# A change to a kernel

A Trainium2 kernel in raw Bass. Each change is traced through the code before it is run; then its result is given, and at the end why.

## The inputs

The reference program's inputs, by name, type and shape:

~~~text
L0_attn_x: float32 [4, 2048, 512]
L0_attn_wq: float32 [512, 512]
L0_attn_wk: float32 [512, 512]
L0_attn_wv: float32 [512, 512]
L0_attn_wo: float32 [512, 512]
L0_ffn_W_r: float32 [512, 512]
L0_ffn_W_k: float32 [512, 512]
L0_ffn_W_v: float32 [512, 512]
L0_ffn_mu_r: float32 [512]
L0_ffn_mu_k: float32 [512]
~~~

## The kernel

This version passes the check below. Parts that the changes do not touch are left out, as marked.

~~~python
from contextlib import ExitStack
import numpy as np
import concourse.bass as bass
from concourse import mybir
F32 = mybir.dt.float32
F32R = mybir.dt.float32r
ALU = mybir.AluOpType
ACT = mybir.ActivationFunctionType
AX_X = mybir.AxisListType.X
P = 128
C = 512
KB = C // P
H = 16
D = C // H
HG = P // D
G = H // HG
UNROLL = 4
T = 512
J = T // P
LN_EPS = 1e-5
DEN_EPS = 1e-6
class BlockNorm:
    def __init__(self, ctx, nc, sem):
        def sb(name, shape):
            return ctx.enter_context(nc.sbuf_tensor(name, shape, F32))
        self.nc = nc
        self.eye = sb("eye_sb", [P, P])
        self.power, self.epsilon, self.three_halves = sb("power", [P, J]), sb("epsilon", [P, J]), sb("three_halves", [P, J])
        self.x1 = [sb(f"x1_sb{i}", [P, J, C]) for i in range(2)]
        self.stats, self.mean_var = sb("f_stats", [P, J, 6]), sb("f_mean_var", [P, J, 2])
        self.rstd, self.xn = sb("f_rstd", [P, 4, J]), sb("f_xn", [P, J, C])
        self.x1_loaded = [sem(f"x1_loaded{i}") for i in range(2)]
        self.stats_done, self.meanvar_ready = sem("f_stats_done"), sem("f_meanvar_ready")
        self.rstd_step, self.rstd_ready, self.xn_ready = sem("f_rstd_step"), sem("f_rstd_ready"), sem("f_xn_ready")
    def statistics(self, dve, slot, loads):
        dve.wait_ge(self.x1_loaded[slot], loads)
        for j in range(J):
            last = self.nc.vector.bn_stats(self.stats[:, j, :], self.x1[slot][:, j, :])
        last.then_inc(self.stats_done, 1)
    def mean_and_variance(self):
        for j in range(J):
            last = self.nc.vector.bn_aggr(self.mean_var[:, j, :], self.stats[:, j, :])
        last.then_inc(self.meanvar_ready, 1)
    def normalize(self, dve, slot, count):
        dve.wait_ge(self.rstd_ready, count)
        for j in range(J):
            last = self.nc.vector.tensor_scalar(self.xn[:, j, :], self.x1[slot][:, j, :], self.mean_var[:, j, 0:1],
                                                self.rstd[:, 3, j:j + 1], ALU.subtract, ALU.mult)
        last.then_inc(self.xn_ready, 1)
    def inverse_deviation(self, pool, count):
        pool.wait_ge(self.meanvar_ready, count)
        inverse_square_root(self.nc, pool, self.mean_var[:, :, 1], [self.rstd[:, i, :] for i in range(4)],
                            self.power[:], self.epsilon[:], self.three_halves[:], self.rstd_step, self.rstd_ready, count)
def inverse_square_root(nc, pool, variance, columns, power, epsilon, three_halves, step, done, count):
    var, y, t, result = columns
    nc.gpsimd.tensor_tensor(var, variance, epsilon, ALU.add).then_inc(step, 1)
    pool.wait_ge(step, 6 * count - 5)
    nc.gpsimd.tensor_tensor(y, var, power, ALU.pow).then_inc(step, 1)
    pool.wait_ge(step, 6 * count - 4)
    nc.gpsimd.tensor_tensor(t, y, y, ALU.mult).then_inc(step, 1)
    pool.wait_ge(step, 6 * count - 3)
    nc.gpsimd.tensor_tensor(t, t, var, ALU.mult).then_inc(step, 1)
    pool.wait_ge(step, 6 * count - 2)
    nc.gpsimd.tensor_tensor(t, t, power, ALU.mult).then_inc(step, 1)
    pool.wait_ge(step, 6 * count - 1)
    nc.gpsimd.tensor_tensor(t, t, three_halves, ALU.add).then_inc(step, 1)
    pool.wait_ge(step, 6 * count)
    nc.gpsimd.tensor_tensor(result, t, y, ALU.mult).then_inc(done, 1)
def attention_phase(nc, sem, norm, x, wq, wk, wv, wo, tables, mask, tri, eye, x1_dram, ffn_raw, ffn_w):
    B, L, _ = x.shape
# ... lines 71 to 77 left out
    with ExitStack() as ctx:
        def sb(name, shape, dt=F32):
            return ctx.enter_context(nc.sbuf_tensor(name, shape, dt))
        def bank(name):
            return ctx.enter_context(nc.psum_tensor(name, [P, 512], F32))
# ... lines 83 to 85 left out
        WK, WQ, WV, WO = range(4)
# ... lines 87 to 90 left out
        zeros_r = sb("zeros_r", [P, C], F32R)
        x_sb = [sb(f"x_sb{u}", [P, C]) for u in range(UNROLL)]
        stats = [sb(f"stats{u}", [P, 6]) for u in range(2)]
        mean_var = [sb(f"mean_var{u}", [P, 2]) for u in range(2)]
        rstd = [sb(f"rstd{u}", [P, 4]) for u in range(2)]
        xn = sb("xn", [P, C])
        xnT_hi = [sb(f"xnT_hi{u}", [P, KB, P], F32R) for u in range(2)]
        xnT_lo = [sb(f"xnT_lo{u}", [P, KB, P], F32R) for u in range(2)]
        k_cos, k_sin, k_sum = sb("k_cos", [P, C]), sb("k_sin", [P, C]), sb("k_sum", [P, C])
        q_cos, q_sin, q_sum = sb("q_cos", [P, C]), sb("q_sin", [P, C]), sb("q_sum", [P, C])
        k_nat = [sb(f"k_nat{u}", [P, C]) for u in range(2)]
        k_hi, k_lo = sb("k_hi", [P, C], F32R), sb("k_lo", [P, C], F32R)
        q_nat, q_norm, v_nat = sb("q_nat", [P, C]), sb("q_norm", [P, C]), sb("v_nat", [P, C])
        prod = sb("prod", [P, C])
        den = sb("den", [P, 3, H])
        kT_hi, kT_lo = sb("kT_hi", [P, G, P], F32R), sb("kT_lo", [P, G, P], F32R)
        qT = sb("qT", [P, G, P])
        qx_hi, qx_lo = sb("qx_hi", [P, G, HG, P], F32R), sb("qx_lo", [P, G, HG, P], F32R)
        probs = sb("probs", [P, G, HG * P])
        state = sb("state", [P, G, P])
        oT_hi, oT_lo = sb("oT_hi", [P, G, P], F32R), sb("oT_lo", [P, G, P], F32R)
        bank0, bank1, bank2, bank3 = bank("bank0"), bank("bank1"), bank("bank2"), bank("bank3")
        bank4, bank5, kcum, kv = bank("bank4"), bank("bank5"), bank("kcum"), bank("kv")
        xnT_ps, outT_ps = bank0, bank0
        attn_ps = bank1
        kT_ps, qT_ps = bank2, bank5
        k_ps, v_ps, q_ps = bank3, bank3, bank4
        score_ps = [bank0, bank1, bank2, bank5]
        consts_loaded, table_loaded, ffn_loaded = sem("consts_loaded"), sem("table_loaded"), sem("ffn_loaded")
        w_loaded = [sem(f"w_loaded{i}") for i in range(4)]
        w_hi_ready, w_lo_ready = sem("w_hi_ready"), sem("w_lo_ready")
        tri_ready, consts_set, zeros_set = sem("tri_ready"), sem("consts_set"), sem("zeros_set")
        x_loaded = [sem(f"x_loaded{u}") for u in range(UNROLL)]
        x1_stored = [sem(f"x1_stored{u}") for u in range(UNROLL)]
        stats_done, meanvar_ready, rstd_ready = sem("stats_done"), sem("meanvar_ready"), sem("rstd_ready")
        rstd_step = sem("rstd_step")
        xn_ready = sem("xn_ready")
        xnT_in_psum, xnT_hi_ready, xnT_ready = sem("xnT_in_psum"), sem("xnT_hi_ready"), sem("xnT_ready")
        k_in_psum, q_in_psum, v_in_psum = sem("k_in_psum"), sem("q_in_psum"), sem("v_in_psum")
        k_rotated, q_rotated = sem("k_rotated"), sem("q_rotated")
        k_summed, q_summed = sem("k_summed"), sem("q_summed")
        k_ready, k_hi_ready, k_split, k_split_used = sem("k_ready"), sem("k_hi_ready"), sem("k_split"), sem("k_split_used")
        q_ready, v_ready = sem("q_ready"), sem("v_ready")
        kcum_ready, kcum_used = sem("kcum_ready"), sem("kcum_used")
        den_summed, den_guarded, den_inverted, q_normed = sem("den_summed"), sem("den_guarded"), sem("den_inverted"), sem("q_normed")
        kT_in_psum, kT_hi_ready, kT_ready = sem("kT_in_psum"), sem("kT_hi_ready"), sem("kT_ready")
        qT_in_psum, qx_ready = sem("qT_in_psum"), sem("qx_ready")
        qx_hi_ready = [sem(f"qx_hi_ready{q}") for q in range(HG)]
        kv_ready, state_ready = sem("kv_ready"), sem("state_ready")
        scores_ready = [sem(f"scores_ready{g}") for g in range(G)]
        scores_free = [sem(f"scores_free{g}") for g in range(G)]
        outT_in_psum, oT_hi_ready, oT_ready = sem("outT_in_psum"), sem("oT_hi_ready"), sem("oT_ready")
        attn_ready, x1_ready = sem("attn_ready"), sem("x1_ready")
        block = ctx.enter_context(nc.Block())
        def heads(ap):
            return ap.rearrange("p (h d) -> p h d", d=D)
        raw = [ffn_raw[0][:, :, :], ffn_raw[1][:, :, :], ffn_raw[2][:, :, :], probs[:, :, :]]
        def split3(psum, lhs_hi, lhs_lo, rhs_hi, rhs_lo, start, stop):
            nc.tensor.matmul(psum, lhs_hi, rhs_hi, start=start, stop=False)
            nc.tensor.matmul(psum, lhs_lo, rhs_hi, start=False, stop=False)
            return nc.tensor.matmul(psum, lhs_hi, rhs_lo, start=False, stop=stop)
        @block.sync
        def _(sp):
            for u in range(2):
                sp.dma_start(x_sb[u][:], x_tiles[u, :, :]).then_inc(x_loaded[u], 16)
            sp.dma_start(raw[WK], w_dram[WK].rearrange("(k p) n -> p k n", p=P)).then_inc(w_loaded[WK], 16)
            for dst, src in ((eye_sb, eye), (tri_sb, tri), (mask_sb, mask)):
# ... lines 158 to 168 left out
            def store(tile, turn, u):
                sp.wait_ge(x1_ready, tile + 2)
                sp.dma_start(x1_tiles[bass.ds(tile, 1), :, :].rearrange("o p c -> (o p) c"),
                             x_sb[u][:]).then_inc(x1_stored[u], 16)
                sp.wait_ge(x1_stored[u], 16 * turn + 16)
            def turns(first, last):
                with sp.Fori(first, last) as turn:
                    for u in range(UNROLL):
                        tile = turn * UNROLL + u
                        store(tile, turn, u)
                        sp.dma_start(x_sb[u][:], x_tiles[bass.ds(tile + UNROLL, 1), :, :].rearrange("o p c -> (o p) c")).then_inc(x_loaded[u], 16)
            turns(0, inner)
            for i in range(2):
                sp.dma_start(norm.x1[i][:, :, :], x1_blocks[i, :, :, :]).then_inc(norm.x1_loaded[i], 16)
            turns(inner, tiles // UNROLL - 1)
            for u in range(UNROLL):
                store(tiles - UNROLL + u, tiles // UNROLL - 1, u)
                if u < 2:
                    sp.dma_start(x_sb[u][:], x_tiles[u, :, :]).then_inc(x_loaded[u], 16)
            for u in range(2):
                sp.wait_ge(x_loaded[u], 16 * (tiles // UNROLL) + 16)
            sp.wait_ge(ffn_loaded, 48)
        @block.tensor
        def _(pe):
            def transpose_xn():
                for k in range(KB):
                    last = nc.tensor.transpose(xnT_ps[:, k * P:(k + 1) * P], xn[:, k * P:(k + 1) * P], eye_sb[:])
                last.then_inc(xnT_in_psum, 1)
            def project(psum, slot, w, blocks=range(KB)):
                for k in blocks:
                    last = split3(psum[:], xnT_hi[slot][:, k, :], xnT_lo[slot][:, k, :],
                                  w_hi[w][:, k, :], w_lo[w][:, k, :], k == 0, k == KB - 1)
                return last
            def step(tile, u):
                ahead, here = (u + 1) % 2, u % 2
                pe.wait_ge(k_ready, tile + 1)
                pe.wait_ge(scores_free[2], tile + 1)
                for g in range(G):
                    last = nc.tensor.transpose(kT_ps[:, g * P:(g + 1) * P], k_nat[here][:, g * P:(g + 1) * P], eye_sb[:])
                last.then_inc(kT_in_psum, 1)
                pe.wait_ge(k_split, tile + 1)
                nc.tensor.matmul(kcum[:], tri_r[:, 0:P], k_hi[:], start=False, stop=False, skip_group_check=True)
                nc.tensor.matmul(kcum[:], tri_r[:, 0:P], k_lo[:], start=False, stop=True,
                                 skip_group_check=True).then_inc(kcum_ready, 1)
                pe.wait_ge(xnT_ready, tile + 2)
                pe.wait_ge(v_ready, tile + 1)
                project(k_ps, ahead, WK).then_inc(k_in_psum, 1)
                pe.wait_ge(kcum_used, tile + 1)
                nc.tensor.matmul(kcum[:], tri_r[:, P:2 * P], k_hi[:], start=False, stop=False, skip_group_check=True)
                nc.tensor.matmul(kcum[:], tri_r[:, P:2 * P], k_lo[:], start=False, stop=True,
                                 skip_group_check=True).then_inc(k_split_used, 1)
                pe.wait_ge(q_normed, tile + 1)
                pe.wait_ge(scores_free[3], tile + 1)
                for g in range(G):
                    last = nc.tensor.transpose(qT_ps[:, g * P:(g + 1) * P], q_norm[:, g * P:(g + 1) * P], eye_sb[:])
                last.then_inc(qT_in_psum, 1)
                pe.wait_ge(q_rotated, tile + 1)
                project(q_ps, ahead, WQ).then_inc(q_in_psum, 1)
                pe.wait_ge(k_rotated, tile + 2)
                project(v_ps, ahead, WV, range(KB // 2))
                pe.wait_ge(state_ready, tile + 1)
                for g in range(G):
                    for h in range(HG):
                        f = g * P + h * D
                        last = nc.tensor.matmul(kv[h * D:(h + 1) * D, g * D:(g + 1) * D], k_nat[here][:, f:f + D],
                                                v_nat[:, f:f + D], start=False, stop=True, skip_group_check=True)
                last.then_inc(kv_ready, 1)
                pe.wait_ge(kT_ready, tile + 1)
                pe.wait_ge(qx_ready, tile + 1)
                pe.wait_ge(x1_ready, tile + 1)
                for g in range(G):
                    split3(score_ps[g][:], kT_hi[:, g, :], kT_lo[:, g, :],
                           qx_hi[:, g, :, :].rearrange("p a b -> p (a b)"),
                           qx_lo[:, g, :, :].rearrange("p a b -> p (a b)"), True, True).then_inc(scores_ready[g], 1)
                pe.wait_ge(scores_free[0], tile + 2)
                for g in range(G):
                    nc.tensor.matmul(outT_ps[:, g * P:(g + 1) * P], state[:, g, :], qT[:, g, :],
                                     start=(g == 0), stop=False, skip_group_check=True)
                for g in range(G):
                    pe.wait_ge(scores_free[g], tile + 2)
                    for h in range(HG):
                        f = g * P + h * D
                        last = nc.tensor.matmul(outT_ps[h * D:(h + 1) * D, g * P:(g + 1) * P], v_nat[:, f:f + D],
                                                probs[:, g, h * P:(h + 1) * P], start=False,
                                                stop=(g == G - 1 and h == HG - 1), skip_group_check=True)
                last.then_inc(outT_in_psum, 1)
                project(v_ps, ahead, WV, range(KB // 2, KB)).then_inc(v_in_psum, 1)
                pe.wait_ge(xn_ready, tile + 3)
                pe.wait_ge(oT_ready, tile + 2)
# ... lines 258 to 278 left out
            with pe.Fori(0, B) as b:
                nc.tensor.matmul(kcum[:], zeros_r[:, 0:P], zeros_r[:], start=True, stop=True, skip_group_check=True)
                nc.tensor.matmul(kv[:], zeros_r[:, 0:P], zeros_r[:], start=True, stop=True,
                                 skip_group_check=True).then_inc(kv_ready, 1)
                with pe.Fori(0, inner) as turn:
                    for u in range(UNROLL):
                        step(b * per_batch + turn * UNROLL + u, u)
        @block.scalar
        def _(act):
            def xnT_high(slot, count):
                act.wait_ge(xnT_in_psum, count)
                nc.scalar.copy(xnT_hi[slot][:, :, :].rearrange("p k n -> p (k n)"), xnT_ps[:]).then_inc(xnT_hi_ready, 1)
            def keys(slot, count):
                act.wait_ge(k_summed, count)
                nc.scalar.activation(k_nat[slot][:], k_sum[:], ACT.Relu).then_inc(k_ready, 1)
                act.wait_ge(k_ready, count)
                nc.scalar.copy(k_hi[:], k_nat[slot][:]).then_inc(k_hi_ready, 1)
            def queries(count):
                act.wait_ge(q_summed, count)
                nc.scalar.activation(q_nat[:], q_sum[:], ACT.Relu).then_inc(q_ready, 1)
            def values(count):
                act.wait_ge(v_in_psum, count)
                nc.scalar.copy(v_nat[:], v_ps[:]).then_inc(v_ready, 1)
            def step(b, tile, u):
                act.wait_ge(kT_in_psum, tile + 1)
                nc.scalar.copy(kT_hi[:, :, :].rearrange("p g n -> p (g n)"), kT_ps[:]).then_inc(kT_hi_ready, 1)
                act.wait_ge(kv_ready, tile + b + 1)
                for q in range(HG):
                    own = slice(q * D, (q + 1) * D)
                    last = nc.scalar.copy(state[own, :, own], kv[own, 0:G * D].rearrange("p (g n) -> p g n", g=G))
                last.then_inc(state_ready, 1)
                act.wait_ge(qT_in_psum, tile + 1)
                nc.scalar.copy(qT[:, :, :].rearrange("p g n -> p (g n)"), qT_ps[:])
                for q in range(HG):
                    own = slice(q * D, (q + 1) * D)
                    nc.scalar.copy(qx_hi[own, :, q, :], qT_ps[own, :].rearrange("p (g n) -> p g n", g=G)).then_inc(qx_hi_ready[q], 1)
                act.wait_ge(k_split_used, tile + 1)
                keys((u + 1) % 2, tile + 2)
                act.wait_ge(q_normed, tile + 1)
                queries(tile + 2)
                act.wait_ge(outT_in_psum, tile + 1)
                nc.scalar.copy(oT_hi[:, :, :].rearrange("p g n -> p (g n)"), outT_ps[:]).then_inc(oT_hi_ready, 1)
                values(tile + 2)
                xnT_high(u % 2, tile + 3)
            for i in (WK, WQ, WV, WO):
                act.wait_ge(w_loaded[i], 16)
                nc.scalar.copy(w_hi[i][:, :, :], raw[i]).then_inc(w_hi_ready, 1)
                if i == WK:
                    xnT_high(0, 1)
            act.wait_ge(consts_loaded, 48)
            nc.scalar.copy(tri_r[:], tri_sb[:]).then_inc(tri_ready, 1)
            keys(0, 1)
            queries(1)
            values(1)
            xnT_high(1, 2)
            act.wait_ge(consts_set, 1)
            act.wait_ge(zeros_set, 1)
            with act.Fori(0, B) as b:
                with act.Fori(0, inner) as turn:
# ... lines 338 to 340 left out
        def _(dve):
            def normalize_stats(slot, loads):
                dve.wait_ge(x_loaded[slot], loads)
                nc.vector.bn_stats(stats[slot % 2][:], x_sb[slot][:]).then_inc(stats_done, 1)
            def mean_and_variance(slot):
                nc.vector.bn_aggr(mean_var[slot % 2][:], stats[slot % 2][:]).then_inc(meanvar_ready, 1)
            def normalize(slot, count):
                dve.wait_ge(rstd_ready, count)
                nc.vector.tensor_scalar(xn[:], x_sb[slot][:], mean_var[slot % 2][:, 0:1], rstd[slot % 2][:, 3:4],
                                        ALU.subtract, ALU.mult).then_inc(xn_ready, 1)
            def xnT_low(slot, count):
                dve.wait_ge(xnT_hi_ready, count)
                nc.vector.tensor_tensor(xnT_lo[slot][:, :, :].rearrange("p k n -> p (k n)"), xnT_ps[:],
                                        xnT_hi[slot][:, :, :].rearrange("p k n -> p (k n)").bitcast(F32),
                                        ALU.subtract).then_inc(xnT_ready, 1)
            def rotate(psum, by_cos, by_sin, position, done):
                pair = table_sb[:, bass.ds(position, 1), :] if not isinstance(position, int) else table_sb[:, position:position + 1, :]
                cos = pair[:, :, 0:D].broadcast_to([P, H, D])
                sin = pair[:, :, D:2 * D].rearrange("p o (f c) -> p o f c", c=2).broadcast_to([P, H, D // 2, 2])
                nc.vector.tensor_tensor(heads(by_cos[:]), heads(psum[:]), cos, ALU.mult)
                swapped = psum[:].rearrange("p (h f c) -> p h f c", h=H, c=2)[:, :, :, ::-1]
                nc.vector.tensor_tensor(by_sin[:].rearrange("p (h f c) -> p h f c", h=H, c=2), swapped, sin,
                                        ALU.mult).then_inc(done, 1)
            def step(turn, tile, all_turn, u):
                dve.wait_ge(q_ready, tile + 1)
                dve.wait_ge(kcum_ready, tile + 1)
                nc.vector.tensor_tensor(prod[:], q_nat[:], kcum[:], ALU.mult).then_inc(kcum_used, 1)
                dve.wait_ge(kcum_used, tile + 1)
                nc.vector.tensor_reduce(den[:, 0, :], heads(prod[:]), AX_X, ALU.add).then_inc(den_summed, 1)
                dve.wait_ge(den_summed, tile + 1)
                nc.vector.tensor_scalar_add(den[:, 1, :], den[:, 0, :], DEN_EPS).then_inc(den_guarded, 1)
                dve.wait_ge(den_guarded, tile + 1)
                nc.vector.reciprocal(den[:, 2, :], den[:, 1, :]).then_inc(den_inverted, 1)
                dve.wait_ge(den_inverted, tile + 1)
                nc.vector.tensor_tensor(heads(q_norm[:]), heads(q_nat[:]),
                                        den[:, 2, :].rearrange("p (h o) -> p h o", o=1).broadcast_to([P, H, D]),
                                        ALU.mult).then_inc(q_normed, 1)
                dve.wait_ge(kT_hi_ready, tile + 1)
                nc.vector.tensor_tensor(kT_lo[:, :, :].rearrange("p g n -> p (g n)"), kT_ps[:],
                                        kT_hi[:, :, :].rearrange("p g n -> p (g n)").bitcast(F32),
                                        ALU.subtract).then_inc(kT_ready, 1)
                dve.wait_ge(k_in_psum, tile + 2)
                dve.wait_ge(k_summed, tile + 1)
                rotate(k_ps, k_cos, k_sin, turn * UNROLL + u + 1, k_rotated)
                ahead = (u + 2) % UNROLL
                normalize_stats(ahead, 16 * all_turn + (16 if u < 2 else 32))
                dve.wait_ge(stats_done, tile + 3)
                for q in range(HG):
                    own = slice(q * D, (q + 1) * D)
                    dve.wait_ge(qx_hi_ready[q], tile + 1)
                    last = nc.vector.tensor_tensor(qx_lo[own, :, q, :], qT_ps[own, :].rearrange("p (g n) -> p g n", g=G),
                                                   qx_hi[own, :, q, :].bitcast(F32), ALU.subtract)
                last.then_inc(qx_ready, 1)
                mean_and_variance(ahead)
                dve.wait_ge(q_in_psum, tile + 2)
                dve.wait_ge(q_summed, tile + 1)
                rotate(q_ps, q_cos, q_sin, turn * UNROLL + u + 1, q_rotated)
                for g in range(G):
                    dve.wait_ge(scores_ready[g], tile + 1)
                    nc.vector.tensor_tensor(probs[:, g, :].rearrange("p (h n) -> p h n", h=HG),
                                            score_ps[g][:].rearrange("p (h n) -> p h n", h=HG),
                                            mask_sb[:].rearrange("p (o n) -> p o n", o=1).broadcast_to([P, HG, P]),
                                            ALU.mult).then_inc(scores_free[g], 1)
                normalize(ahead, tile + 3)
                dve.wait_ge(oT_hi_ready, tile + 1)
                nc.vector.tensor_tensor(oT_lo[:, :, :].rearrange("p g n -> p (g n)"), outT_ps[:],
                                        oT_hi[:, :, :].rearrange("p g n -> p (g n)").bitcast(F32),
                                        ALU.subtract).then_inc(oT_ready, 1)
                xnT_low(u % 2, tile + 3)
                dve.wait_ge(attn_ready, tile + 1)
                nc.vector.tensor_tensor(x_sb[u][:], x_sb[u][:], attn_ps[:], ALU.add).then_inc(x1_ready, 1)
            nc.vector.memset(norm.power[:], -0.5)
            nc.vector.memset(norm.epsilon[:], LN_EPS)
            nc.vector.memset(norm.three_halves[:], 1.5)
            nc.vector.memset(state[:, :, :], 0.0)
            nc.vector.memset(zeros_r[:].bitcast(F32), 0.0).then_inc(consts_set, 1)
            for u in range(2):
                normalize_stats(u, 16)
                dve.wait_ge(stats_done, u + 1)
                mean_and_variance(u)
            normalize(0, 1)
            for free in (oT_ready, x1_ready, *scores_free):
                dve.sem_inc(free, 1)
            for i in (WK, WQ, WV, WO):
                dve.wait_ge(w_hi_ready, i + 1)
                nc.vector.tensor_tensor(w_lo[i][:, :, :], raw[i], w_hi[i][:, :, :].bitcast(F32),
                                        ALU.subtract).then_inc(w_lo_ready, 1)
                if i == WK:
                    xnT_low(0, 1)
                    normalize(1, 2)
                if i == WQ:
                    dve.wait_ge(table_loaded, 16)
                    dve.wait_ge(k_in_psum, 1)
                    rotate(k_ps, k_cos, k_sin, 0, k_rotated)
            dve.wait_ge(q_in_psum, 1)
            rotate(q_ps, q_cos, q_sin, 0, q_rotated)
            xnT_low(1, 2)
            dve.wait_ge(zeros_set, 1)
            def batch(b):
                with dve.Fori(0, inner) as turn:
                    for u in range(UNROLL):
                        step(turn, b * per_batch + turn * UNROLL + u, b * inner + turn + 0, u)
            with dve.Fori(0, B - 1) as b:
                batch(b)
            norm.statistics(dve, 0, 16)
            dve.wait_ge(norm.stats_done, 1)
            norm.mean_and_variance()
            batch(B - 1)
            norm.normalize(dve, 0, 1)
        @block.gpsimd
        def _(pool):
            def inverse_deviation(slot, count):
                pool.wait_ge(meanvar_ready, count)
                inverse_square_root(nc, pool, mean_var[slot][:, 1:2], [rstd[slot][:, i:i + 1] for i in range(4)],
                                    norm.power[:, 0:1], norm.epsilon[:, 0:1], norm.three_halves[:, 0:1],
                                    rstd_step, rstd_ready, count)
            def keys(count):
                pool.wait_ge(k_rotated, count)
                nc.gpsimd.tensor_tensor(k_sum[:], k_cos[:], k_sin[:], ALU.add).then_inc(k_summed, 1)
            def queries(count):
                pool.wait_ge(q_rotated, count)
                nc.gpsimd.tensor_tensor(q_sum[:], q_cos[:], q_sin[:], ALU.add).then_inc(q_summed, 1)
            def keys_low(slot, count):
                pool.wait_ge(k_hi_ready, count)
                nc.gpsimd.tensor_tensor(k_lo[:], k_nat[slot][:], k_hi[:].bitcast(F32), ALU.subtract).then_inc(k_split, 1)
            def step(tile, u):
                pool.wait_ge(k_ready, tile + 1)
                keys(tile + 2)
                inverse_deviation(u % 2, tile + 3)
                pool.wait_ge(q_ready, tile + 1)
                queries(tile + 2)
                keys_low((u + 1) % 2, tile + 2)
            pool.wait_ge(consts_set, 1)
            inverse_deviation(0, 1)
            inverse_deviation(1, 2)
            nc.gpsimd.memset(qx_hi[:, :, :, :].bitcast(F32), 0.0)
            nc.gpsimd.memset(qx_lo[:, :, :, :].bitcast(F32), 0.0).then_inc(zeros_set, 1)
            keys(1)
            queries(1)
            keys_low(0, 1)
            def batch(b):
                with pool.Fori(0, inner) as turn:
                    for u in range(UNROLL):
                        step(b * per_batch + turn * UNROLL + u, u)
            with pool.Fori(0, B - 1) as b:
                batch(b)
            norm.inverse_deviation(pool, 1)
            batch(B - 1)
def mix_phase(nc, sem, norm, x1_dram, w_raw, mu, out, blocks_per_batch):
    N = blocks_per_batch
    blocks = x1_dram.shape[0] // T
    B = blocks // N
    x1_blocks = x1_dram.rearrange("(n j p) c -> n p j c", p=P, j=J)
    out_tiles = out.rearrange("b (n p) c -> (b n) p c", p=P)
    x1_sb, x1_loaded, xn, xn_ready = norm.x1, norm.x1_loaded, norm.xn, norm.xn_ready
    with ExitStack() as ctx:
        def sb(name, shape, dt=F32):
            return ctx.enter_context(nc.sbuf_tensor(name, shape, dt))
        WR, WK, WV = range(3)
# ... lines 500 to 514 left out
        xT_ps = [ctx.enter_context(nc.psum_tensor(f"xT_ps{i}", [P, 512], F32)) for i in range(2)]
        k_ps = [ctx.enter_context(nc.psum_tensor(f"f_k_ps{i}", [P, 512], F32)) for i in range(2)]
        xT_ps += k_ps
        r_ps = [ctx.enter_context(nc.psum_tensor(f"f_r_ps{i}", [P, 512], F32)) for i in range(2)]
        v_ps = [ctx.enter_context(nc.psum_tensor(f"f_v_ps{i}", [P, 512], F32)) for i in range(2)]
# ... lines 520 to 522 left out
        def sems(name):
            return [sem(f"{name}{i}") for i in range(4)]
# ... lines 525 to 530 left out
        block = ctx.enter_context(nc.Block())
        def split3(psum, lhs_hi, lhs_lo, rhs_hi, rhs_lo, start, stop):
            nc.tensor.matmul(psum, lhs_hi, rhs_hi, start=start, stop=False)
            nc.tensor.matmul(psum, lhs_lo, rhs_hi, start=False, stop=False)
            return nc.tensor.matmul(psum, lhs_hi, rhs_lo, start=False, stop=stop)
# ... lines 536 to 538 left out
            def store(n, j):
                sp.wait_ge(result_ready[j], n + 1 + (j >= 2))
                sp.dma_start(out_tiles[bass.ds(n * J + j, 1), :, :].rearrange("o p c -> (o p) c"), result[j % 2][:]).then_inc(stored[j], 16)
# ... lines 542 to 557 left out
            def transposes(n):
                pe.wait_ge(xn_ready, n + 1)
                for k in range(KB):
                    if k >= 2:
                        pe.wait_ge(relu_done[k], n + 1)
                    for j in range(J):
                        last = nc.tensor.transpose(xT_ps[k][:, j * P:(j + 1) * P], xn[:, j, k * P:(k + 1) * P], norm.eye[:])
                    last.then_inc(xT_in_psum[k], 1)
            def step(n):
                for m in range(KB):
                    pe.wait_ge(relu_done[(m + 2) % 4], n + 1)
                    for k in range(KB):
                        if m == 0:
                            pe.wait_ge(m_ready[1][k], n + 1)
                        last = split3(k_ps[m % 2][:], w_hi[WK][:, k, m * P:(m + 1) * P], w_lo[WK][:, k, m * P:(m + 1) * P],
                                      m_hi[1][:, k, :], m_lo[1][:, k, :], k == 0, k == KB - 1)
                    last.then_inc(k_in_psum[m], 1)
                for j in range(J):
                    tok = slice(j * P, (j + 1) * P)
                    pe.wait_ge(gate_ready[(j + 2) % 4], n + 1)
                    if j == 0:
                        pe.wait_ge(w_lo_ready, 3)
                    for k in range(KB):
                        if j == 0:
                            pe.wait_ge(m_ready[0][k], n + 1)
                        last = split3(r_ps[j % 2][:], m_hi[0][:, k, tok], m_lo[0][:, k, tok],
                                      w_hi[WR][:, k, :], w_lo[WR][:, k, :], k == 0, k == KB - 1)
                    last.then_inc(r_in_psum[j], 1)
                transposes(n + 1)
                for j in range(J):
                    tok = slice(j * P, (j + 1) * P)
                    pe.wait_ge(gated_ready[(j + 2) % 4], n + 1 + (j >= 2))
                    for k in range(KB):
                        if j == 0:
                            pe.wait_ge(ka_ready[k], n + 1 + (k >= 2))
                        last = split3(v_ps[j % 2][:], ka_hi[:, k, tok], ka_lo[:, k, tok],
                                      w_hi[WV][:, k, :], w_lo[WV][:, k, :], k == 0, k == KB - 1)
                    last.then_inc(v_in_psum[j], 1)
# ... lines 596 to 603 left out
        @block.scalar
        def _(act):
            def part_of_previous(m, k, count):
                act.wait_ge(xT_ready[k], count)
                nc.scalar.activation(part[m][k % 2][:], xT[:, k, 0:T], ACT.Copy,
                                     scale=rest_sb[:, m, k:k + 1]).then_inc(part_ready[m], 1)
            def mixed_high(m, k, count):
                act.wait_ge(mixed_ready[m], count * KB - (KB - 1 - k))
                nc.scalar.copy(m_hi[m][:, k, :], mixed[m][k % 2][:]).then_inc(m_hi_ready[m], 1)
            def gather_xT(count):
                for k in range(KB):
                    act.wait_ge(xT_in_psum[k], count)
                    act.wait_ge(carried, count)
                    nc.scalar.copy(xT[:, k, 1:T + 1], xT_ps[k][:]).then_inc(xT_ready[k], 1)
            def mix_keys(count):
                part_of_previous(1, 0, count)
                for k in range(KB):
                    if k + 1 < KB:
                        part_of_previous(1, k + 1, count)
                    mixed_high(1, k, count)
            def step(n):
                part_of_previous(0, 0, n + 1)
                for k in range(KB):
                    if k + 1 < KB:
                        part_of_previous(0, k + 1, n + 1)
                    mixed_high(0, k, n + 1)
                    act.wait_ge(k_in_psum[k], n + 1)
                    nc.scalar.activation(k_relu[k % 2][:], k_ps[k % 2][:], ACT.Relu).then_inc(relu_done[k], 1)
                    if k >= 1:
                        act.wait_ge(square_done[k - 1], n + 1)
                        nc.scalar.copy(ka_hi[:, k - 1, :], k_square[(k - 1) % 2][:]).then_inc(ka_hi_ready[k - 1], 1)
                act.wait_ge(square_done[KB - 1], n + 1)
                nc.scalar.copy(ka_hi[:, KB - 1, :], k_square[(KB - 1) % 2][:]).then_inc(ka_hi_ready[KB - 1], 1)
                for j in range(J):
                    act.wait_ge(r_in_psum[j], n + 1)
                    act.wait_ge(gated_ready[j], n + 1)
                    nc.scalar.activation(gate[:, j, :], r_ps[j % 2][:], ACT.Sigmoid).then_inc(gate_ready[j], 1)
                gather_xT(n + 2)
                mix_keys(n + 2)
            def weights_high(w):
                nc.scalar.copy(w_hi[w][:, :, :], w_raw[w][:, :, :]).then_inc(w_hi_ready, 1)
            weights_high(WK)
            gather_xT(1)
            act.wait_ge(rest_ready, 1)
            mix_keys(1)
            weights_high(WR)
# ... lines 650 to 654 left out
        def _(dve):
            def mix(m, k, count):
                dve.wait_ge(part_ready[m], count * KB - (KB - 1 - k))
                if k >= 2:
                    dve.wait_ge(m_ready[m][k - 2], count)
                nc.vector.scalar_tensor_tensor(mixed[m][k % 2][:], xT[:, k, 1:T + 1], mu_sb[:, m, k:k + 1],
                                               part[m][k % 2][:], ALU.mult, ALU.add).then_inc(mixed_ready[m], 1)
            def mixed_low(m, k, count):
                dve.wait_ge(m_hi_ready[m], count * KB - (KB - 1 - k))
                nc.vector.tensor_tensor(m_lo[m][:, k, :], mixed[m][k % 2][:], m_hi[m][:, k, :].bitcast(F32),
                                        ALU.subtract).then_inc(m_ready[m][k], 1)
            def activation_low(k, count):
                dve.wait_ge(ka_hi_ready[k], count)
                nc.vector.tensor_tensor(ka_lo[:, k, :], k_square[k % 2][:], ka_hi[:, k, :].bitcast(F32),
                                        ALU.subtract).then_inc(ka_ready[k], 1)
            def apply_gate(j, n):
                dve.wait_ge(v_in_psum[j], n + 1)
                dve.wait_ge(gate_ready[j], n + 1 + (j >= 2))
                dve.wait_ge(result_ready[(j + 2) % 4], n + 1)
                nc.vector.tensor_tensor(gated[j % 2][:], v_ps[j % 2][:], gate[:, j, :], ALU.mult).then_inc(gated_ready[j], 1)
            def step(n, i, loads):
                mix(0, 0, n + 1)
                for k in range(KB):
                    if k + 1 < KB:
                        mix(0, k + 1, n + 1)
                    mixed_low(0, k, n + 1)
                    if 1 <= k < KB - 1:
                        activation_low(k - 1, n + 1)
                slot = (i + 1) % 2
                norm.statistics(dve, slot, loads)
                activation_low(KB - 2, n + 1)
                dve.wait_ge(norm.stats_done, n + 2)
                if i + 1 < N:
                    nc.vector.tensor_copy(xT[:, :, 0:1], xT[:, :, T:T + 1]).then_inc(carried, 1)
                else:
                    nc.vector.memset(xT[:, :, 0:1], 0.0).then_inc(carried, 1)
                norm.mean_and_variance()
                activation_low(KB - 1, n + 1)
                norm.normalize(dve, slot, n + 2)
                mix(1, 0, n + 2)
                mix(1, 1, n + 2)
                mixed_low(1, 0, n + 2)
                apply_gate(0, n)
                mix(1, 2, n + 2)
                mixed_low(1, 1, n + 2)
                apply_gate(1, n)
                mix(1, 3, n + 2)
                mixed_low(1, 2, n + 2)
                mixed_low(1, 3, n + 2)
                apply_gate(2, n)
                apply_gate(3, n)
# ... lines 706 to 710 left out
            def weights_low(w, count):
                dve.wait_ge(w_hi_ready, count)
                nc.vector.tensor_tensor(w_lo[w][:, :, :], w_raw[w][:, :, :], w_hi[w][:, :, :].bitcast(F32),
                                        ALU.subtract).then_inc(w_lo_ready, 1)
            weights_low(WK, 1)
            mix(1, 0, 1)
# ... lines 717 to 726 left out
        def _(pool):
            def step(n, i):
                for m in range(KB):
                    pool.wait_ge(relu_done[m], n + 1 + (m >= 2))
                    pool.wait_ge(ka_ready[(m + 2) % 4], n + 1)
                    nc.gpsimd.tensor_tensor(k_square[m % 2][:], k_relu[m % 2][:], k_relu[m % 2][:], ALU.mult).then_inc(square_done[m], 1)
                norm.inverse_deviation(pool, n + 2)
                for j in range(J):
                    pool.wait_ge(gated_ready[j], n + 2)
                    pool.wait_ge(stored[(j + 2) % 4], n * 16 + 16)
                    nc.gpsimd.tensor_tensor(result[j % 2][:], gated[j % 2][:], x1_sb[i % 2][:, j, :], ALU.add).then_inc(result_ready[j], 1)
            for i in (2, 3):
                pool.sem_inc(ka_ready[i], 1)
# ... lines 740 to 744 left out
def layer(nc, x, wq, wk, wv, wo, w_r, w_k, w_v, mu, tables, mask, tri, eye, out):
    B, L, _ = x.shape
    x1_dram = nc.dram_tensor("x1_dram", [B * L, C], F32, kind="Internal").ap()
    with ExitStack() as ctx:
        def sem(name):
            return ctx.enter_context(nc.semaphore(name))
        ffn_raw = [ctx.enter_context(nc.sbuf_tensor(f"ffn_raw{i}", [P, KB, C], F32)) for i in range(3)]
        norm = BlockNorm(ctx, nc, sem)
        attention_phase(nc, sem, norm, x, wq, wk, wv, wo, tables, mask, tri, eye, x1_dram, ffn_raw, [w_r, w_k, w_v])
        mix_phase(nc, sem, norm, x1_dram, ffn_raw, mu, out, L // 512)
# ... lines 755 to 764 left out
    after = np.float32(1.0) - upto
    return {"tables": table, "mask": upto, "tri": np.concatenate([upto, after], axis=1),
            "eye": np.eye(P, dtype=np.float32)}
def kernel(L0_attn_x, L0_attn_wq, L0_attn_wk, L0_attn_wv, L0_attn_wo, L0_ffn_W_r, L0_ffn_W_k, L0_ffn_W_v,
# ... lines 769 to 781 left out
    ins = {name: nc.dram_tensor(f"in_{name}", a.shape, F32, kind="ExternalInput").ap() for name, a in arrays.items()}
    out = nc.dram_tensor("out", x.shape, F32, kind="ExternalOutput").ap()
# ... lines 784 to 787 left out
~~~

## The check

Each version is built for the chip and then run in the instruction-level simulator with its race detector on. The run must end, and the outputs must be finite and agree with the reference within bounds. A version can fail by a data race, a semaphore race, a deadlock, NaN or inf, wrong values, a read of memory that it has not written, or a refusal by the build. The simulator fills memory that was never written with NaN and refuses most reads of bytes that still belong to an earlier tile. The race detector takes semaphore waits and drains, with what follows from them, as order. Queue order serves between TensorE's matmuls and transposes, except in the row-tile case below; on another engine it does not order a compute instruction's write after an earlier compute instruction's read, whatever the distance. It also counts as data races, when nothing orders them, two engines on one PSUM bank and 32-partition quadrant, reads included; two matmuls from different row tiles of one tiling mode into one bank and quadrant; and two Pool instructions in which different Q7 cores both read or both write the same 16 partitions, the cores being counted from each operand's start partition. A wait on an engine's compute instruction covers its earlier compute instructions. Most reads of SBUF or PSUM bytes last written under another tensor's name are refused, padding included.

## Change 1, to the kernel above

~~~diff
--- before.py
+++ after.py
@@ -103,9 +103,10 @@
         q_nat, q_norm, v_nat = sb("q_nat", [P, C]), sb("q_norm", [P, C]), sb("v_nat", [P, C])
         prod = sb("prod", [P, C])
         den = sb("den", [P, 3, H])
-        kT_hi, kT_lo = sb("kT_hi", [P, G, P], F32R), sb("kT_lo", [P, G, P], F32R)
+        kT_pair = [sb(f"kT_pair{i}", [P, G, P], F32R) for i in range(2)]
         qT = sb("qT", [P, G, P])
-        qx_hi, qx_lo = sb("qx_hi", [P, G, HG, P], F32R), sb("qx_lo", [P, G, HG, P], F32R)
+        qx_hi = [sb(f"qx_hi{i}", [P, G, 2, P], F32R) for i in range(2)]
+        qx_lo = [sb(f"qx_lo{i}", [P, G, 2, P], F32R) for i in range(2)]
         probs = sb("probs", [P, G, HG * P])
         state = sb("state", [P, G, P])
         oT_hi, oT_lo = sb("oT_hi", [P, G, P], F32R), sb("oT_lo", [P, G, P], F32R)
@@ -133,8 +134,9 @@
         q_ready, v_ready = sem("q_ready"), sem("v_ready")
         kcum_ready, kcum_used = sem("kcum_ready"), sem("kcum_used")
         den_summed, den_guarded, den_inverted, q_normed = sem("den_summed"), sem("den_guarded"), sem("den_inverted"), sem("q_normed")
-        kT_in_psum, kT_hi_ready, kT_ready = sem("kT_in_psum"), sem("kT_hi_ready"), sem("kT_ready")
-        qT_in_psum, qx_ready = sem("qT_in_psum"), sem("qx_ready")
+        kT_in_psum, kT_ready = sem("kT_in_psum"), sem("kT_ready")
+        kT_hi_ready = [sem(f"kT_hi_ready{i}") for i in range(2)]
+        qT_in_psum, qx_ready, qx_doubled, qT_ready = sem("qT_in_psum"), sem("qx_ready"), sem("qx_doubled"), sem("qT_ready")
         qx_hi_ready = [sem(f"qx_hi_ready{q}") for q in range(HG)]
         kv_ready, state_ready = sem("kv_ready"), sem("state_ready")
         scores_ready = [sem(f"scores_ready{g}") for g in range(G)]
@@ -142,6 +144,7 @@
         outT_in_psum, oT_hi_ready, oT_ready = sem("outT_in_psum"), sem("oT_hi_ready"), sem("oT_ready")
         attn_ready, x1_ready = sem("attn_ready"), sem("x1_ready")
         block = ctx.enter_context(nc.Block())
+        half = [slice(0, P // 2), slice(P // 2, P)]
         def heads(ap):
             return ap.rearrange("p (h d) -> p h d", d=D)
         raw = [ffn_raw[0][:, :, :], ffn_raw[1][:, :, :], ffn_raw[2][:, :, :], probs[:, :, :]]
@@ -183,9 +186,9 @@
             turns(inner, tiles // UNROLL - 1)
             for u in range(UNROLL):
                 store(tiles - UNROLL + u, tiles // UNROLL - 1, u)
-                if u < 2:
+                if u < 3:
                     sp.dma_start(x_sb[u][:], x_tiles[u, :, :]).then_inc(x_loaded[u], 16)
-            for u in range(2):
+            for u in range(3):
                 sp.wait_ge(x_loaded[u], 16 * (tiles // UNROLL) + 16)
             sp.wait_ge(ffn_loaded, 48)
         @block.tensor
@@ -235,11 +238,18 @@
                 last.then_inc(kv_ready, 1)
                 pe.wait_ge(kT_ready, tile + 1)
                 pe.wait_ge(qx_ready, tile + 1)
+                pe.wait_ge(qx_doubled, tile + 1)
                 pe.wait_ge(x1_ready, tile + 1)
                 for g in range(G):
-                    split3(score_ps[g][:], kT_hi[:, g, :], kT_lo[:, g, :],
-                           qx_hi[:, g, :, :].rearrange("p a b -> p (a b)"),
-                           qx_lo[:, g, :, :].rearrange("p a b -> p (a b)"), True, True).then_inc(scores_ready[g], 1)
+                    if g == G - 1:
+                        pe.wait_ge(qT_ready, tile + 1)
+                    for i in range(2):
+                        pair_ps = score_ps[g][:, i * 2 * P:(i + 1) * 2 * P]
+                        nc.tensor.matmul(pair_ps, kT_pair[i][:, g, :], qx_hi[i][:, g, :, :].rearrange("p a b -> p (a b)"),
+                                         start=True, stop=False, skip_group_check=True)
+                        last = nc.tensor.matmul(pair_ps, kT_pair[i][:, g, :], qx_lo[i][:, g, :, :].rearrange("p a b -> p (a b)"),
+                                                start=False, stop=True, skip_group_check=True)
+                    last.then_inc(scores_ready[g], 1)
                 pe.wait_ge(scores_free[0], tile + 2)
                 for g in range(G):
                     nc.tensor.matmul(outT_ps[:, g * P:(g + 1) * P], state[:, g, :], qT[:, g, :],
@@ -301,17 +311,26 @@
                 nc.scalar.copy(v_nat[:], v_ps[:]).then_inc(v_ready, 1)
             def step(b, tile, u):
                 act.wait_ge(kT_in_psum, tile + 1)
-                nc.scalar.copy(kT_hi[:, :, :].rearrange("p g n -> p (g n)"), kT_ps[:]).then_inc(kT_hi_ready, 1)
+                for i in range(2):
+                    nc.scalar.copy(kT_pair[i][half[i], :, :].rearrange("p g n -> p (g n)"),
+                                   kT_ps[half[i], :]).then_inc(kT_hi_ready[i], 1)
                 act.wait_ge(kv_ready, tile + b + 1)
                 for q in range(HG):
                     own = slice(q * D, (q + 1) * D)
                     last = nc.scalar.copy(state[own, :, own], kv[own, 0:G * D].rearrange("p (g n) -> p g n", g=G))
                 last.then_inc(state_ready, 1)
                 act.wait_ge(qT_in_psum, tile + 1)
-                nc.scalar.copy(qT[:, :, :].rearrange("p g n -> p (g n)"), qT_ps[:])
                 for q in range(HG):
                     own = slice(q * D, (q + 1) * D)
-                    nc.scalar.copy(qx_hi[own, :, q, :], qT_ps[own, :].rearrange("p (g n) -> p g n", g=G)).then_inc(qx_hi_ready[q], 1)
+                    nc.scalar.copy(qx_hi[q // 2][own, :, q % 2, :],
+                                   qT_ps[own, :].rearrange("p (g n) -> p g n", g=G)).then_inc(qx_hi_ready[q], 1)
+                for q in range(HG):
+                    own, other = slice(q * D, (q + 1) * D), slice((q + 2) % 4 * D, ((q + 2) % 4 + 1) * D)
+                    act.wait_ge(qx_hi_ready[q], tile + 1)
+                    last = nc.scalar.copy(qx_hi[q // 2][other, :, q % 2, :], qx_hi[q // 2][own, :, q % 2, :])
+                last.then_inc(qx_doubled, 1)
+                act.wait_ge(qx_ready, tile + 1)
+                nc.scalar.copy(qT[:, :, :].rearrange("p g n -> p (g n)"), qT_ps[:]).then_inc(qT_ready, 1)
                 act.wait_ge(k_split_used, tile + 1)
                 keys((u + 1) % 2, tile + 2)
                 act.wait_ge(q_normed, tile + 1)
@@ -375,23 +394,21 @@
                 nc.vector.tensor_tensor(heads(q_norm[:]), heads(q_nat[:]),
                                         den[:, 2, :].rearrange("p (h o) -> p h o", o=1).broadcast_to([P, H, D]),
                                         ALU.mult).then_inc(q_normed, 1)
-                dve.wait_ge(kT_hi_ready, tile + 1)
-                nc.vector.tensor_tensor(kT_lo[:, :, :].rearrange("p g n -> p (g n)"), kT_ps[:],
-                                        kT_hi[:, :, :].rearrange("p g n -> p (g n)").bitcast(F32),
-                                        ALU.subtract).then_inc(kT_ready, 1)
+                for i in range(2):
+                    dve.wait_ge(kT_hi_ready[i], tile + 1)
+                    last = nc.vector.tensor_tensor(kT_pair[i][half[1 - i], :, :].rearrange("p g n -> p (g n)"), kT_ps[half[i], :],
+                                                   kT_pair[i][half[i], :, :].rearrange("p g n -> p (g n)").bitcast(F32),
+                                                   ALU.subtract)
+                last.then_inc(kT_ready, 1)
                 dve.wait_ge(k_in_psum, tile + 2)
                 dve.wait_ge(k_summed, tile + 1)
                 rotate(k_ps, k_cos, k_sin, turn * UNROLL + u + 1, k_rotated)
-                ahead = (u + 2) % UNROLL
-                normalize_stats(ahead, 16 * all_turn + (16 if u < 2 else 32))
-                dve.wait_ge(stats_done, tile + 3)
                 for q in range(HG):
                     own = slice(q * D, (q + 1) * D)
                     dve.wait_ge(qx_hi_ready[q], tile + 1)
-                    last = nc.vector.tensor_tensor(qx_lo[own, :, q, :], qT_ps[own, :].rearrange("p (g n) -> p g n", g=G),
-                                                   qx_hi[own, :, q, :].bitcast(F32), ALU.subtract)
+                    last = nc.vector.tensor_tensor(qx_lo[q // 2][own, :, q % 2, :], qT_ps[own, :].rearrange("p (g n) -> p g n", g=G),
+                                                   qx_hi[q // 2][own, :, q % 2, :].bitcast(F32), ALU.subtract)
                 last.then_inc(qx_ready, 1)
-                mean_and_variance(ahead)
                 dve.wait_ge(q_in_psum, tile + 2)
                 dve.wait_ge(q_summed, tile + 1)
                 rotate(q_ps, q_cos, q_sin, turn * UNROLL + u + 1, q_rotated)
@@ -401,14 +418,17 @@
                                             score_ps[g][:].rearrange("p (h n) -> p h n", h=HG),
                                             mask_sb[:].rearrange("p (o n) -> p o n", o=1).broadcast_to([P, HG, P]),
                                             ALU.mult).then_inc(scores_free[g], 1)
-                normalize(ahead, tile + 3)
+                normalize((u + 2) % UNROLL, tile + 3)
                 dve.wait_ge(oT_hi_ready, tile + 1)
                 nc.vector.tensor_tensor(oT_lo[:, :, :].rearrange("p g n -> p (g n)"), outT_ps[:],
                                         oT_hi[:, :, :].rearrange("p g n -> p (g n)").bitcast(F32),
                                         ALU.subtract).then_inc(oT_ready, 1)
                 xnT_low(u % 2, tile + 3)
+                normalize_stats((u + 3) % UNROLL, 16 * all_turn + (16 if u == 0 else 32))
+                dve.wait_ge(stats_done, tile + 4)
                 dve.wait_ge(attn_ready, tile + 1)
                 nc.vector.tensor_tensor(x_sb[u][:], x_sb[u][:], attn_ps[:], ALU.add).then_inc(x1_ready, 1)
+                mean_and_variance((u + 3) % UNROLL)
             nc.vector.memset(norm.power[:], -0.5)
             nc.vector.memset(norm.epsilon[:], LN_EPS)
             nc.vector.memset(norm.three_halves[:], 1.5)
@@ -435,6 +455,9 @@
             dve.wait_ge(q_in_psum, 1)
             rotate(q_ps, q_cos, q_sin, 0, q_rotated)
             xnT_low(1, 2)
+            normalize_stats(2, 16)
+            dve.wait_ge(stats_done, 3)
+            mean_and_variance(2)
             dve.wait_ge(zeros_set, 1)
             def batch(b):
                 with dve.Fori(0, inner) as turn:
@@ -464,20 +487,23 @@
                 pool.wait_ge(k_hi_ready, count)
                 nc.gpsimd.tensor_tensor(k_lo[:], k_nat[slot][:], k_hi[:].bitcast(F32), ALU.subtract).then_inc(k_split, 1)
             def step(tile, u):
+                inverse_deviation((u + 1) % 2, tile + 4)
                 pool.wait_ge(k_ready, tile + 1)
                 keys(tile + 2)
-                inverse_deviation(u % 2, tile + 3)
                 pool.wait_ge(q_ready, tile + 1)
                 queries(tile + 2)
                 keys_low((u + 1) % 2, tile + 2)
             pool.wait_ge(consts_set, 1)
             inverse_deviation(0, 1)
             inverse_deviation(1, 2)
-            nc.gpsimd.memset(qx_hi[:, :, :, :].bitcast(F32), 0.0)
-            nc.gpsimd.memset(qx_lo[:, :, :, :].bitcast(F32), 0.0).then_inc(zeros_set, 1)
+            for i in range(2):
+                nc.gpsimd.memset(qx_hi[i][:, :, :, :].bitcast(F32), 0.0)
+                last = nc.gpsimd.memset(qx_lo[i][:, :, :, :].bitcast(F32), 0.0)
+            last.then_inc(zeros_set, 1)
             keys(1)
             queries(1)
             keys_low(0, 1)
+            inverse_deviation(0, 3)
             def batch(b):
                 with pool.Fori(0, inner) as turn:
                     for u in range(UNROLL):
~~~

### Trace

**Step 1. The diff in order.**
- `kT_hi, kT_lo` become `kT_pair[0..1]`, each [P, G, P]. `qx_hi`/`qx_lo` become two tiles each, [P, G, 2, P].
- `kT_hi_ready` becomes two semaphores. `qx_doubled` and `qT_ready` are new, as is `half`, the slices 0:64 and 64:128.
- SP: the tail reloads slots 0 to 2 and waits on three.
- PE: adds waits on `qx_doubled` and, at g == 3, on `qT_ready`. Scores take two 256-column halves per bank with two matmuls each.
- ACT: copies kT by halves and copies each qx_hi quarter into a second quarter. The qT copy moves behind `qx_ready`.
- DVE: kT low parts cross halves. Statistics run for tile+3 at the end of the step, with `mean_and_variance` after the x1 add. Tile 2's statistics join the preamble.
- Pool: `inverse_deviation((u + 1) % 2, tile + 4)` goes first in the step. The memsets cover four tiles, and the preamble gains `inverse_deviation(0, 3)`.

**Step 2. Is the score product still complete?** `kT_pair[0]` holds high(k) of rows 0..63 on partitions 0..63 and low(k) of those same rows on 64..127. For q=0, `own` is 0:32 and `other` is 64:96, so `qx_hi[0]` column 0 carries the high query in both. The first matmul sums hi·hi and lo·hi. The second has `qx_lo` only on `own`, with zeros from the memset elsewhere, and adds hi·lo. For q=3, `own` is 96:128, `other` is 32:64, and the tile is pair 1, column 1, which is consistent. The three products of `split3` are all there.

**Step 3. Accumulation flags.** Half i=0 of a bank starts with `start=True` and is finished before half i=1 issues its own `start=True`. The Trainium skill's PSUM page says that a `first_mm` clears bits over the bank and not the data, so the finished first half keeps its values. No group is left open.

**Step 4. Do bank 2 readers collide?** ACT reads `kT_ps` partitions 0..63, then 64..127. DVE reads 0..63 after `kT_hi_ready[0]` and 64..127 after `kT_hi_ready[1]`. While DVE is on quadrants 0 and 1, ACT is on 2 and 3. PE overwrites the bank only after `pe.wait_ge(kT_ready, tile + 1)`. Closed. The two SBUF/PSUM inputs of the DVE instruction start on the same partition; only the output is shifted, to a multiple of 32.

**Step 5. Bank 5.** DVE reads quadrant q after `qx_hi_ready[q]`. ACT's whole-bank qT copy waits for `qx_ready`, after all four DVE reads. PE writes `score_ps[3]` only after `qT_ready`. Closed.

**Step 6. Reuse of `qx_hi` and `kT_pair`.** ACT's next writes follow `qT_in_psum` and `kT_in_psum`. PE raises these after its score matmuls, themselves behind `qx_doubled`, `qx_ready` and `kT_ready`. That covers ACT's own reads of `qx_hi` as well. The zeros precede everything through `zeros_set`, which both ACT and DVE await.

**Step 7. Load counts.** At u=0 slot 3 holds tile 4·all_turn+3, load number all_turn+1, so 16·all_turn+16. At u=1 slot 0 needs one load more, 16·all_turn+32. With R = tiles // 4, the last step (u=3) asks slot 2 for 16(R−1)+32 = 16R+16, which the third extra load supplies after the store of tile−1. That store needs `x1_ready` at tile+1, reached in the preceding step. Counts agree.

**Step 8. Statistics slots.** In the preamble, `normalize_stats(2, 16)` overwrites `stats[0]`. Its old reader, the first `bn_aggr`, is covered by `rstd_ready` 1, which Pool raises after `meanvar_ready` 1. The old reader of `mean_var[0]`, `normalize(0, 1)`, is covered through `xn_ready`, the PE transposes and `xnT_hi_ready`. `stats_done` is 3 there and 4 in step 0, matching `tile + 4`.

**Step 9. Can Pool begin its step 0?** It first executes `pool.wait_ge(meanvar_ready, 4)`. The preamble gives `meanvar_ready` three increments, for slots 0, 1 and 2. The fourth is `mean_and_variance((u + 3) % UNROLL)`, now the last instruction of DVE step 0. Does DVE reach it without Pool's step 0?
- DVE's `k_summed` and `q_summed` waits at 1 are met by Pool's preamble `keys(1)` and `queries(1)`.
- `normalize(2, 3)` waits for `rstd_ready` 3, met by the preamble's `inverse_deviation(0, 3)`.
- Next is `dve.wait_ge(oT_hi_ready, tile + 1)`, so `oT_hi_ready` ≥ 1.

**Step 10. Who raises `oT_hi_ready`?** Only ACT's copy of `outT_ps` in its step. The DVE seeding loop names `oT_ready, x1_ready, *scores_free`, not `oT_hi_ready`. In step 0 ACT comes to that copy after `keys((u + 1) % 2, tile + 2)`, whose first line is `act.wait_ge(k_summed, 2)`, and after `queries(2)`, which waits for `q_summed` 2.

**Step 11. Who raises `k_summed` to 2?** Pool's `keys(tile + 2)` in step 0, which now stands behind `inverse_deviation(1, 4)` in program order. The cycle is:
- Pool waits for `meanvar_ready` 4, from the end of DVE step 0.
- DVE waits for `oT_hi_ready` 1, from ACT after its keys.
- ACT waits for `k_summed` 2, from Pool after `meanvar_ready` 4.

Could another increment break it? `k_summed` is raised only in Pool's `keys`, and `meanvar_ready` of this phase only in DVE's `mean_and_variance(slot)`. `BlockNorm` uses the separate `f_meanvar_ready`. Nothing breaks it. In the old order Pool did `keys(tile + 2)` first and then waited for a `meanvar_ready` raised mid-step, before `oT_hi_ready` was needed.

**Step 12. Remaining places.** PE's missing lines 258 to 278 and ACT's 338 to 340 are left out. PE makes none of Pool's increments here, and ACT's order inside `step` is printed. ACT reads `qx_hi` as F32R without a bitcast in the doubling copy; the Trainium skill does not say that this is refused. Replacing tiles by halves of equal total size adds no SBUF: `kT_pair` equals the two old kT tiles, and the four qx tiles equal the old two.

**Step 13. Weighing.** The data paths, banks and counts close. The three-engine cycle in step 0 holds on every schedule, because each edge is program order on one engine plus a wait with a single source. The forecast is that the kernel stops in the first attention step with Pool, DVE and ACT waiting on each other.

Verdict before the run: it deadlocks (chance of passing: 3 in 100).

### Result

The version deadlocked.

~~~text
DeadlockException: Deadlock detected!
simulate(): machine quiescent with 42 timeline(s) still parked — deadlock:
  core 0 I-1235: parked on SemWait { wait: SyncWait { sync_type: semaphore, id: 177, ant_name: Some("oT_hi_ready"), wait_mode: sem_ge_reg, wait_value: None, wait_reg: Some("DVE_tmp_1173") }, receive_overhead_ns: 7 }
  core 0 I-1841: parked on SemWait { wait: SyncWait { sync_type: semaphore, id: 128, ant_name: Some("meanvar_ready"), wait_mode: sem_ge_reg, wait_value: None, wait_reg: Some("Pool_tmp_1838") }, receive_overhead_ns: 35 }
  core 0 I-4148: parked on SemWait { wait: SyncWait { sync_type: semaphore, id: 180, ant_name: Some("x1_ready"), wait_mode: sem_ge_reg, wait_value: None, wait_reg: Some("SP_tmp_75") }, receive_overhead_ns: 0 }
  core 0 I-443: parked on SemWait { wait: SyncWait { sync_type: semaphore, id: 178, ant_name: Some("oT_ready"), wait_mode: sem_ge_reg, wait_value: None, wait_reg: Some("PE_tmp_325") }, receive_overhead_ns: 29 }
[cut]
~~~

## Trying a fix

Steps 9 to 11 found it: DVE I-1235 on `oT_hi_ready` and Pool I-1841 on `meanvar_ready` are two corners; the ACT corner is not in the cut message. Pool must feed ACT's keys and queries before awaiting the end-of-step variance.

~~~diff
--- before.py
+++ after.py
@@ -488,5 +488,4 @@
                 nc.gpsimd.tensor_tensor(k_lo[:], k_nat[slot][:], k_hi[:].bitcast(F32), ALU.subtract).then_inc(k_split, 1)
             def step(tile, u):
-                inverse_deviation((u + 1) % 2, tile + 4)
                 pool.wait_ge(k_ready, tile + 1)
                 keys(tile + 2)
@@ -494,4 +493,5 @@
                 queries(tile + 2)
                 keys_low((u + 1) % 2, tile + 2)
+                inverse_deviation((u + 1) % 2, tile + 4)
             pool.wait_ge(consts_set, 1)
             inverse_deviation(0, 1)
~~~

Pool now raises `k_summed`, `q_summed` and `k_split` before waiting for `meanvar_ready` at `tile + 4`. The next DVE step needs only those counts until `normalize` asks for `rstd_ready` at `tile + 4`. Slots and counts stay as they were. The remaining risk is a fault the early stop hid, in the doubled queries, the half-bank scores or a left-out PE line. The printed orders close, so passing is likely. Chance of passing: 88 in 100.

The patched version passed the check.

The run confirms that Pool's new order ends the cycle and that the doubled queries, half-bank scores and load counts pass the check; the patched version was not run on a chip. The patch cures the fault and adds no wait. It keeps the inversion for `tile + 4` and gives up only its first place in Pool's step.

## Why change 1 failed

Each queue runs in order and each awaited count here has one source, so a wait is safe only if its producer needs nothing queued behind it; this rule comes from the code. Before the change, `mean_and_variance(ahead)` stood ahead of DVE's `oT_hi_ready` wait, and Pool did `keys(tile + 2)` before its inversion. A chip would hang too (not run): the Trainium skill's page on debugging hangs names an unsatisfiable set of semaphore waits as a cause.

The trace in hindsight. The trace's forecast of a deadlock was right, and steps 9 to 11 decided it. Step 8 rests in part on left-out PE preamble lines, where it says the reader is covered "through `xn_ready`, the PE transposes and `xnT_hi_ready`"; step 12 names its own gaps. The patched version keeps the kT and qx layout, the two matmuls per half bank, the F32R doubling copy and the load counts, so the check accepts those; how they behave on a chip was not tried.

To carry over. When a computation is moved one iteration ahead, recount the increments that the preamble gives against the first in-loop wait, and follow the producer of the missing increment through every engine for a dependence on work queued behind that wait.
